# A change to a kernel

A Trainium2 kernel in raw Bass. Each change is traced through the code before it is run; then its result is given, and at the end why.

## The inputs

From the reference program:

~~~python
kernel_name = 'mk_flamingo_gated_d1_seqx_r8_a9c8e6'
~~~

The reference program's inputs, by name, type and shape:

~~~text
x: float32 [16, 128, 256]
ctx_2048: float32 [16, 128, 256]
g_xattn: float32 [1]
g_ffn: float32 [1]
L0_xattn_Wq: float32 [256, 256]
L0_xattn_Wk: float32 [256, 256]
L0_xattn_Wv: float32 [256, 256]
L0_ffn_wq_gate: int32 [704, 256]
L0_ffn_s_gate: float32 [704]
L0_ffn_wq_up: int32 [704, 256]
L0_ffn_s_up: float32 [704]
L0_ffn_wq_down: int32 [256, 704]
L0_ffn_s_down: float32 [256]
~~~

## The kernel

This version passes the check below. Parts that the changes do not touch are left out, as marked.

~~~python
from contextlib import ExitStack
import concourse.bass as bass
from concourse import mybir
ALU = mybir.AluOpType
ACT = mybir.ActivationFunctionType
AX = mybir.AxisListType
F32 = mybir.dt.float32
F32R = mybir.dt.float32r
F16 = mybir.dt.float16
I32 = mybir.dt.int32
P = 128
HD = 8
LN_EPS = 1e-5
RMS_EPS = 1e-6
ZERO_POINT = 128.0
MID_SCALE = 0.375 ** 0.2
START_SCALE = (0.375 * MID_SCALE) ** 0.2
START_BITS = 1594644007.0
RSQRT_STEPS = 9
F32R_INTEGERS = 4096.0
BLOCK = 32
SLOTW = HD + 1
HEADS_PER_OCTET = 8
LOOP = False
def build_program(nc, x, ctx, g_xattn, g_ffn, Wq, Wk, Wv, wq_gate, s_gate, wq_up, s_up, wq_down, s_down, out):
    B, S, D = x.shape
    HID = wq_gate.shape[0]
    H = D // HD
    KC = D // P
    NJ = -(-HID // P)
    LAST = HID - (NJ - 1) * P
    PAIRS = B // 2
    OCTETS = H // HEADS_PER_OCTET
    GROUPS = H // 4
    TOK = 2 * S
    assert S == P and D == 2 * P and H == 32 and B % 2 == 0 and NJ == 6
    def rows(j):
        return P if j < NJ - 1 else LAST
    def place(n):
        region, i, quadrant = (n // 12, n % 12 // 4, n % 4) if n < 24 else (2, (n - 24) // 4, n % 4)
        head = 12 * region + 3 * quadrant + i if region < 2 else 24 + 2 * quadrant + i
        return head, region, quadrant, i
    TASKS = ["turn0", "ffn3", "ffn4", "out0", "stackq0", "stackk0", "qk0", "v0", "ffn5", "y0",
             "turn1", "turn2", "y1", "out1", "stackq1", "stackk1", "qk1", "v1", "ffn0", "ffn1", "ffn2"]
    PREP = {"ffn3": 0, "ffn4": 1, "ffn5": 2, "y0": 3, "turn2": 4, "y1": 5, "ffn0": 6, "ffn1": 7, "ffn2": 8}
    NBANK = 3
    def exists(p, task):
        if task in PREP and p == 0:
            return True
        if task in ("ffn3", "ffn4", "ffn5", "y0", "y1"):
            return 0 <= p - 2 < PAIRS
        if task in ("turn2", "ffn0", "ffn1", "ffn2"):
            return 0 <= p - 1 < PAIRS
        b = 2 * p + int(task[-1])
        ahead = {"out": -1, "sta": 1, "v": 1, "v0": 1, "v1": 1, "tur": 2, "qk0": 2, "qk1": 2}[task[:3]]
        return 0 <= b + ahead < B
    FIRST, FIRST_STEADY, LAST_STEADY = -2, 2, PAIRS - 2
    def use(p, task):
        pos = TASKS.index(task)
        q = p if isinstance(p, int) else FIRST_STEADY
        n = sum(exists(i, t) for i in range(FIRST, q + 1) for k, t in enumerate(TASKS)
                if k % NBANK == pos % NBANK and (i < q or k <= pos))
        return pos % NBANK, n if isinstance(p, int) else n + len(TASKS) // NBANK * (p - FIRST_STEADY)
    def since(v, least):
        return v >= least if isinstance(v, int) else True
    with ExitStack() as stack:
        def sb(name, shape, dt=F32):
            return stack.enter_context(nc.sbuf_tensor(name, shape, dt))
        def sem(name):
            return stack.enter_context(nc.semaphore(name))
        x_all = sb("x_all", [P, B, D])
        ctx_sb = sb("ctx_sb", [P, 2, D])
# ... lines 73 to 92 left out
        ident16 = sb("ident16", [P, P], F16)
        stats = sb("stats", [P, 2, 6])
        mean_var = sb("mean_var", [P, 2, 2])
        xn = sb("xn", [P, 2, D])
        x1n = sb("x1n", [P, 2, D])
# ... lines 98 to 126 left out
        y_sb = sb("y_sb", [P, 2, D])
        score_ps = [stack.enter_context(nc.psum_tensor(f"score_ps{i}", [P, HEADS_PER_OCTET, P], F32)) for i in range(2)]
        pv_ps = stack.enter_context(nc.psum_tensor("pv_ps", [P, 512], F32))
        bank = [stack.enter_context(nc.psum_tensor(f"bank{i}", [P, 512], F32)) for i in range(NBANK)]
# ... lines 131 to 147 left out
        w_max_steps = sem("w_max_steps")
        w_max_turned = sem("w_max_turned")
# ... lines 150 to 157 left out
        stats_ready = sem("stats_ready")
        mean_ready = sem("mean_ready")
        xn_ready = sem("xn_ready")
        stats2_ready = sem("stats2_ready")
        mean2_ready = sem("mean2_ready")
# ... lines 163 to 189 left out
        result_ready = sem("result_ready")
        def tile_of(b):
            if isinstance(b, int):
                return x_all[:, b, :]
            return x_all[:, bass.ds(b, 1), :].rearrange("p a d -> p (a d)")
        def dram_tile(t, b):
            if isinstance(b, int):
                return t[b]
            return t[bass.ds(b, 1)].rearrange("a s d -> (a s) d")
        def head_view(n, part):
            per, first, count = ((3, 0, 8), (2, 24, 4))[part]
            return bass.AP(v_blocks, (n * H + first) * BLOCK,
                           [[2 * H * BLOCK, P], [per * BLOCK, count], [BLOCK + SLOTW, per], [1, HD]])
        def run(eng, iteration, first=FIRST):
            for p in range(first, FIRST_STEADY):
                iteration(p)
            if LOOP:
                with eng.Fori(FIRST_STEADY, LAST_STEADY + 1) as p:
                    iteration(p)
            else:
                for p in range(FIRST_STEADY, LAST_STEADY + 1):
                    iteration(p)
            for p in range(LAST_STEADY + 1, PAIRS + 2):
                iteration(p)
        def here(p, task):
            return exists(p, task) if isinstance(p, int) else True
        def has_tile(p, b):
            return 0 <= b < B if isinstance(p, int) else True
        block = stack.enter_context(nc.Block())
        @block.sync
        def _(sp):
            sp.dma_start(w_raw[:, 0, :, :], Wq.rearrange("(c p) d -> p c d", p=P)).then_inc(w_loaded, 16)
            for c, w in enumerate((Wk, Wv)):
                both = w.rearrange("(p two) d -> p two d", two=2)
                sp.dma_start(w_raw[:, 1:3, c, :], both).then_inc(w_loaded, 16)
            sp.dma_start(x_all[:, 0, :], x[0]).then_inc(x_loaded[0], 16)
            sp.dma_start(ctx_sb[:, 0, :], ctx[0]).then_inc(ctx_loaded[0], 16)
            sp.dma_start(x_all[:, 1, :], x[1]).then_inc(x_loaded[1], 16)
            sp.dma_start(ctx_sb[:, 1, :], ctx[1]).then_inc(ctx_loaded[1], 16)
            sp.dma_start(gates[:, 0:1], g_xattn.rearrange("(a d) -> a d", a=1).to_broadcast([P, 1])).then_inc(small_loaded, 16)
            sp.dma_start(gates[:, 1:2], g_ffn.rearrange("(a d) -> a d", a=1).to_broadcast([P, 1])).then_inc(small_loaded, 16)
            sp.dma_start(down_scale[:], s_down.rearrange("(a d) -> a d", a=1).to_broadcast([P, D])).then_inc(small_loaded, 16)
            full = (NJ - 1) * P
            for k, s in enumerate((s_gate, s_up)):
                with nc.allow_non_contiguous_dma(reason="704 scales, one to a partition"):
                    sp.dma_start(scales[:, k, 0:NJ - 1], s[0:full].rearrange("(j p) -> p j", p=P)).then_inc(small_loaded, 16)
                sp.dma_start(scales[0:LAST, k, NJ - 1:NJ], s[full:HID].rearrange("(p j) -> p j", j=1)).then_inc(small_loaded, 16)
            for k, w in enumerate((wq_gate, wq_up)):
                sp.dma_start(gu_int[:, k, 0:NJ - 1, :], w[0:full, :].rearrange("(j p) d -> p j d", p=P)).then_inc(ffn_w_loaded, 16)
                sp.dma_start(gu_int[0:LAST, k, NJ - 1, :], w[full:HID, :]).then_inc(ffn_w_loaded, 16)
            sp.dma_start(dn_int[:], wq_down.rearrange("(c p) h -> p c h", p=P)).then_inc(ffn_w_loaded, 16)
            sp.dma_start(x_all[:, 2:B, :], x[2:B].rearrange("b p d -> p b d")).then_inc(x_loaded[2], 16)
            def iteration(p):
                for e in range(2):
                    b = 2 * p + e
                    if has_tile(p, b + 1):
                        n = 1 - e
                        k, m = use(p, f"stackk{e}")
                        sp.wait_ge(drained[k], m)
                        if not since(b, 1):
                            sp.wait_ge(km_zeroed, 1)
                        for j in range(4):
                            sp.dma_start(k_masked[BLOCK * j:BLOCK * (j + 1), n, j, :, :],
                                         k_stack[BLOCK * j:BLOCK * (j + 1), n, :, :]).then_inc(km_loaded[n], 16)
                    if has_tile(p, b + 2) and has_tile(p, b + 4):
                        sp.wait_ge(ctx_turned, b + 3)
                        sp.dma_start(ctx_sb[:, e, :], dram_tile(ctx, b + 4)).then_inc(ctx_loaded[e], 16)
                    if e == 0 and (not isinstance(p, int) or p >= 2):
                        for k in range(2):
                            done = 2 * (p - 2) + k
                            sp.wait_ge(result_ready, done + 1)
                            sp.dma_start(dram_tile(out, done), tile_of(done)).then_inc(stored, 16)
            for p in range(FIRST, FIRST_STEADY):
                iteration(p)
            if LOOP:
                with sp.Fori(FIRST_STEADY, PAIRS - 2) as p:
                    iteration(p)
            else:
                for p in range(FIRST_STEADY, PAIRS - 2):
                    iteration(p)
            for p in range(PAIRS - 2, PAIRS + 2):
                iteration(p)
            sp.wait_ge(stored, 16 * B)
        @block.gpsimd
        def _(pool):
            nc.gpsimd.memset(ident[:], 0.0).then_inc(ident_zeroed, 1)
            pool.wait_ge(ident_zeroed, 1)
            nc.gpsimd.affine_select(out=ident[:], in_=ident[:], compare_op=ALU.not_equal, fill=1.0, base=0,
                                    pattern=[[-1, P]], channel_multiplier=1).then_inc(ident_ready, 1)
            pool.wait_ge(ident_ready, 1)
            nc.gpsimd.tensor_copy(ident16[:], ident[:]).then_inc(ident16_ready, 1)
            nc.gpsimd.memset(k_masked[:].bitcast(F32), 0.0).then_inc(km_zeroed, 1)
            nc.gpsimd.memset(v_blocks[:], 0.0).then_inc(v_zeroed, 1)
            pool.wait_ge(v_zeroed, 1)
            for e in range(2):
                v = v_blocks[:, e, 0:24 * BLOCK].rearrange("p (t c) -> p t c", c=3 * BLOCK)
                for i in range(3):
                    nc.gpsimd.memset(v[:, :, i * (BLOCK + SLOTW) + HD:i * (BLOCK + SLOTW) + HD + 1], 1.0)
                w = v_blocks[:, e, 24 * BLOCK:].rearrange("p (t c) -> p t c", c=2 * BLOCK)
                for i in range(2):
                    nc.gpsimd.memset(w[:, :, i * (BLOCK + SLOTW) + HD:i * (BLOCK + SLOTW) + HD + 1], 1.0)
                last = nc.gpsimd.memset(w[:, :, 3 * SLOTW - 1:3 * SLOTW], 1.0)
            last.then_inc(v_ready_ones, 1)
            def split_qk(p, e):
                b = 2 * p + e
                if not has_tile(p, b + 2):
                    return
                pool.wait_ge(qk_hi_ready, b + 3)
                nc.gpsimd.tensor_tensor(qk_parts[:, :, 1, :], qk_unit[:], qk_parts[:, :, 0, :],
                                        ALU.subtract).then_inc(qk_lo_ready, 1)
            def split_hidden(p, q, j):
                n = NJ * (p - q) + j
                pool.wait_ge(h_hi_ready, n + 1)
                r = rows(j)
                nc.gpsimd.tensor_tensor(h_lo[0:r, j, :], hidden[0:r, j % 2, :], h_hi[0:r, j, :].bitcast(F32),
                                        ALU.subtract).then_inc(h_lo_ready, 1)
            def add_attention(p, e):
                b = 2 * p + e - 1
                if has_tile(p, b):
                    k, n = use(p, f"out{e}")
                    pool.wait_ge(drained[k], n)
                    nc.gpsimd.tensor_tensor(tile_of(b), tile_of(b), attn[:], ALU.add).then_inc(x1_ready, 1)
            def add_y(p, e):
                done = 2 * (p - 2) + e
                k, n = use(p, f"y{e}")
                pool.wait_ge(drained[k], n)
                nc.gpsimd.tensor_tensor(y_sb[:, e, :], y_sb[:, e, :], down_scale[:], ALU.mult).then_inc(y_scaled, 1)
                pool.wait_ge(y_scaled, done + 1)
                nc.gpsimd.tensor_tensor(tile_of(done), tile_of(done), y_sb[:, e, :], ALU.add).then_inc(result_ready, 1)
            def real(p, task):
                return here(p, task) and not (isinstance(p, int) and p == 0)
            def iteration(p):
                if real(p, "ffn3"):
                    split_hidden(p, 2, 3)
                    split_hidden(p, 2, 4)
                add_attention(p, 0)
                if real(p, "ffn5"):
                    split_hidden(p, 2, 5)
                split_qk(p, 0)
                if real(p, "y0"):
                    add_y(p, 0)
                    add_y(p, 1)
                add_attention(p, 1)
                if real(p, "ffn0"):
                    split_hidden(p, 1, 0)
                split_qk(p, 1)
                if real(p, "ffn0"):
                    split_hidden(p, 1, 1)
                    split_hidden(p, 1, 2)
            run(pool, iteration)
        @block.scalar
        def _(act):
            for m in range(3):
                act.wait_ge(w_turned, m + 1)
                nc.scalar.copy(w_hi[:, :, m * D:(m + 1) * D],
                               score_ps[m % 2][:, 0:4, :].rearrange("p (k a) n -> p k (a n)", k=KC)
                               ).then_inc(w_hi_ready, 1)
            act.wait_ge(small_loaded, 16 * 7)
            nc.scalar.activation(tanh_gates[:], gates[:], ACT.Tanh).then_inc(tanh_ready, 1)
            def exp_octet(p, e, t):
                b = 2 * p + e
                o = OCTETS * b + t
                if not has_tile(p, b):
                    return
                act.wait_ge(scores_ready, o + 1)
                if since(o, 2):
                    act.wait_ge(pv_done, o - 1)
                nc.scalar.activation(probs[:, t % 2, :], score_ps[t % 2][:].rearrange("p h n -> p (h n)"),
                                     ACT.Exp, scale=float(HD) ** 0.5).then_inc(probs_ready, 1)
            def drain_pv(p, e):
                b = 2 * p + e
                if has_tile(p, b - 1):
                    act.wait_ge(pv_done, OCTETS * b)
                    nc.scalar.copy(o_turned[:, 1 - e, :], pv_ps[:, 0:3 * P]).then_inc(o_turned_ready, 1)
            def drain_v(p, e):
# ... lines 365 to 368 left out
                k, m = use(p, f"v{e}")
                act.wait_ge(filled[k], m)
                if not since(b, 0):
                    act.wait_ge(v_ready_ones, 1)
                src = bank[k][:, 0:24 * HD].rearrange("p (t i d) -> p t i d", i=3, d=HD)
                nc.scalar.copy(head_view(n, 0), src)
                src = bank[k][:, 24 * HD:D].rearrange("p (t i d) -> p t i d", i=2, d=HD)
                nc.scalar.copy(head_view(n, 1), src).then_inc(drained[k], 1)
            def turn_hi(p, e):
                b = 2 * p + e
                if has_tile(p, b + 2):
                    k, m = use(p, f"turn{e}")
                    act.wait_ge(filled[k], m)
                    nc.scalar.copy(xc_hi[:, e, :, :].rearrange("p a n -> p (a n)"), bank[k][:]).then_inc(xc_hi_ready, 1)
            def stack_keys(p, e):
                b = 2 * p + e
                if has_tile(p, b + 1):
                    k, m = use(p, f"stackk{e}")
                    act.wait_ge(filled[k], m)
                    nc.scalar.copy(k_stack[:, 1 - e, :, :].rearrange("p g n -> p (g n)"),
                                   bank[k][:].bitcast(F16)).then_inc(drained[k], 1)
            def square(p, e):
                b = 2 * p + e
                if has_tile(p, b + 2):
                    k, m = use(p, f"qk{e}")
                    act.wait_ge(filled[k], m)
                    if since(b, -1):
                        act.wait_ge(sums_ready, b + 2)
                    nc.scalar.activation(squares[:], bank[k][:], ACT.Square).then_inc(squares_ready, 1)
                    if since(b, -1):
                        act.wait_ge(unit_ready, b + 2)
                    nc.scalar.copy(qk_raw[:].rearrange("p h d -> p (h d)"), bank[k][:]).then_inc(drained[k], 1)
            def normalize(p, e):
                b = 2 * p + e + 3
                if has_tile(p, b):
                    act.wait_ge(norm_bias_ready, b + 1)
                    nc.scalar.activation(xn[:, 1 - e, :], tile_of(b), ACT.Identity, bias=norm_bias[:, 0:1],
                                         scale=root_y[:, 2 * H:2 * H + 1]).then_inc(xn_ready, 1)
            def normalize2(p, e):
                b = 2 * p + e - 1
                if has_tile(p, b):
                    act.wait_ge(norm_bias_ready, b + 5)
                    nc.scalar.activation(x1n[:, 1 - e, :], tile_of(b), ACT.Identity, bias=norm_bias[:, 1:2],
                                         scale=root_y[:, 2 * H + 1:2 * H + 2]).then_inc(x1n_ready, 1)
            def drain_y(p, e):
                task = f"y{e}"
                if not here(p, task):
                    return
                k, m = use(p, task)
                if isinstance(p, int) and p == 0:
                    prep(task, k, m)
                    return
                done = 2 * (p - 2) + e
                act.wait_ge(filled[k], m)
                if since(done, 2):
                    act.wait_ge(result_ready, done - 1)
                nc.scalar.copy(y_sb[:, e, :], bank[k][:, 0:D]).then_inc(drained[k], 1)
            def tanh_chunk(p, q, j):
                task = f"ffn{j}"
                if not here(p, task):
                    return
                k, m = use(p, task)
                if isinstance(p, int) and p == 0:
                    prep(task, k, m)
                    return
                n = NJ * (p - q) + j
                act.wait_ge(filled[k], m)
                if since(n, 2):
                    act.wait_ge(silu2_ready, n - 1)
                r = rows(j)
                nc.scalar.activation(tanh_g[0:r, j % 2, :], bank[k][0:r, 0:TOK], ACT.Tanh,
                                     scale=half_gate[0:r, j:j + 1]).then_inc(tanh_g_ready, 1)
            def prep(task, k, m):
                part = PREP[task]
                act.wait_ge(filled[k], m)
                if part < NJ:
                    nc.scalar.copy(gu_hi[:, part, :, :, 0:rows(part)],
# ... lines 446 to 452 left out
            def turn2_hi(p):
                if not here(p, "turn2"):
                    return
                k, m = use(p, "turn2")
                if isinstance(p, int) and p == 0:
                    prep("turn2", k, m)
                    return
                act.wait_ge(filled[k], m)
                nc.scalar.copy(x2_hi[:].rearrange("p c n -> p (c n)"), bank[k][:]).then_inc(x2_hi_ready, 1)
            def iteration(p):
                first = isinstance(p, int) and p == 0
                if first:
                    act.wait_ge(scale_steps, 2)
                exp_octet(p, 0, 0)
                drain_pv(p, 0)
                turn_hi(p, 0)
                tanh_chunk(p, 2, 3)
                tanh_chunk(p, 2, 4)
                exp_octet(p, 0, 1)
                stack_keys(p, 0)
                square(p, 0)
                exp_octet(p, 0, 2)
                drain_v(p, 0)
                tanh_chunk(p, 2, 5)
                exp_octet(p, 0, 3)
                normalize2(p, 0)
                normalize(p, 0)
                drain_y(p, 0)
                exp_octet(p, 1, 0)
                drain_pv(p, 1)
                turn_hi(p, 1)
                turn2_hi(p)
                drain_y(p, 1)
                exp_octet(p, 1, 1)
                stack_keys(p, 1)
                square(p, 1)
                exp_octet(p, 1, 2)
                drain_v(p, 1)
                tanh_chunk(p, 1, 0)
                exp_octet(p, 1, 3)
                normalize2(p, 1)
                normalize(p, 1)
                tanh_chunk(p, 1, 1)
                tanh_chunk(p, 1, 2)
            run(act, iteration)
        @block.vector
        def _(dve):
            nc.vector.memset(mean_var[:], 1.0)
            nc.vector.memset(root_in[:], 1.0)
            nc.vector.memset(weight_max[:], 0.0)
            for m in range(3):
                dve.wait_ge(w_hi_ready, m + 1)
                nc.vector.tensor_tensor(w_lo[:, :, m * D:(m + 1) * D],
                                        score_ps[m % 2][:, 0:4, :].rearrange("p (k a) n -> p k (a n)", k=KC),
                                        w_hi[:, :, m * D:(m + 1) * D].bitcast(F32), ALU.subtract).then_inc(w_lo_ready, 1)
            def statistics(p, e):
                b = 2 * p + e + 3
                if not has_tile(p, b):
                    return
                if isinstance(b, int) and b <= 2:
                    dve.wait_ge(x_loaded[b], 16)
                nc.vector.bn_stats(stats[:, 0, :], tile_of(b)).then_inc(stats_ready, 1)
            def mean(p, e):
                b = 2 * p + e + 3
                if has_tile(p, b):
                    dve.wait_ge(stats_ready, b + 1)
                    nc.vector.bn_aggr(mean_var[:, 0, :], stats[:, 0, :]).then_inc(mean_ready, 1)
            def mean2(p, e):
                b = 2 * p + e - 1
                if has_tile(p, b):
                    dve.wait_ge(stats2_ready, b + 1)
                    nc.vector.bn_aggr(mean_var[:, 1, :], stats[:, 1, :]).then_inc(mean2_ready, 1)
            def has_roots(p, b):
                return -3 <= b <= B if isinstance(p, int) else True
            def root_inputs(p, e):
                b = 2 * p + e
                if not has_roots(p, b):
                    return
                if has_tile(p, b + 2):
                    dve.wait_ge(sums_ready, b + 3)
                    nc.vector.tensor_scalar(root_in[:, 0:2 * H], sums[:], HD * RMS_EPS, None, ALU.add)
                if has_tile(p, b + 3):
                    dve.wait_ge(mean_ready, b + 4)
                if has_tile(p, b - 1):
                    dve.wait_ge(mean2_ready, b)
                nc.vector.tensor_scalar(root_in[:, 2 * H:], mean_var[:, :, 1], LN_EPS, None,
                                        ALU.add).then_inc(root_in_ready, 1)
            def root(p, e, first, last):
                b = 2 * p + e
                if not has_roots(p, b):
                    return
                for step in range(first, last):
                    if step == 0:
                        dve.wait_ge(root_in_ready, b + 4)
                        if since(b, -2):
                            dve.wait_ge(xn_ready, min(b + 3, B) if isinstance(b, int) else b + 3)
                        if since(b, 2):
                            dve.wait_ge(x1n_ready, b - 1)
                        bits = nc.vector.tensor_scalar(root_y[:].bitcast(I32), root_in[:].bitcast(I32), -0.5, START_BITS, ALU.mult, ALU.add)
                        bits.then_inc(root_steps, 1)
                        continue
                    dve.wait_ge(root_steps, RSQRT_STEPS * (b + 3) + step)
                    scale = START_SCALE if step <= 4 else MID_SCALE
                    k = (step - 1) % 4
                    if k == 0:
                        ins = nc.vector.tensor_tensor(root_xy[:], root_in[:], root_y[:], ALU.mult)
                    elif k == 1:
                        ins = nc.vector.tensor_tensor(root_v[:], root_xy[:], root_y[:], ALU.mult)
                    elif k == 2:
                        ins = nc.vector.scalar_tensor_tensor(out=root_p[:], in0=root_v[:], scalar=-10 / 3 * scale ** 2,
                                                             in1=root_v[:], op0=ALU.add, op1=ALU.mult)
                    else:
                        ins = nc.vector.scalar_tensor_tensor(out=root_y[:], in0=root_p[:], scalar=5 * scale ** 4,
                                                             in1=root_y[:], op0=ALU.add, op1=ALU.mult)
                    ins.then_inc(root_steps, 1)
            def bias(p, e):
                b = 2 * p + e
                if has_roots(p, b):
                    dve.wait_ge(root_steps, RSQRT_STEPS * (b + 4))
                    nc.vector.scalar_tensor_tensor(out=norm_bias[:], in0=mean_var[:, :, 0], scalar=-1.0, in1=root_y[:, 2 * H:],
                                                   op0=ALU.mult, op1=ALU.mult).then_inc(norm_bias_ready, 1)
            def turn_lo(p, e):
                b = 2 * p + e
                if has_tile(p, b + 2):
                    k, m = use(p, f"turn{e}")
                    dve.wait_ge(filled[k], m)
                    dve.wait_ge(xc_hi_ready, b + 3)
                    nc.vector.tensor_tensor(xc_lo[:, e, :, :].rearrange("p a n -> p (a n)"), bank[k][:],
                                            xc_hi[:, e, :, :].rearrange("p a n -> p (a n)").bitcast(F32),
                                            ALU.subtract).then_inc(drained[k], 1)
            def sum_squares(p, e):
                b = 2 * p + e
                if has_tile(p, b + 2):
                    dve.wait_ge(squares_ready, b + 3)
                    nc.vector.tensor_reduce(sums[:], squares[:].rearrange("p (h d) -> p h d", d=HD), AX.X,
                                            ALU.add).then_inc(sums_ready, 1)
            def qk_norm(p, e):
# ... lines 590 to 594 left out
                dve.wait_ge(drained[k], m)
                if since(b, -1):
                    dve.wait_ge(qk_lo_ready, b + 2)
                nc.vector.tensor_tensor(qk_unit[:], qk_raw[:],
                                        root_y[:, 0:2 * H].unsqueeze(2).to_broadcast([P, 2 * H, HD]),
                                        ALU.mult).then_inc(unit_ready, 1)
            def qk_upper(p, e):
                b = 2 * p + e
                if not has_tile(p, b + 2):
                    return
                dve.wait_ge(unit_ready, b + 3)
                if since(b, -1):
                    k, m = use(p, f"stackk{e}")
                    dve.wait_ge(filled[k], m)
                nc.vector.tensor_copy(qk_parts[:, :, 0, :], qk_unit[:]).then_inc(qk_hi_ready, 1)
            def qk_double(p, e):
                b = 2 * p + e
                if not has_tile(p, b + 1):
                    return
                dve.wait_ge(qk_lo_ready, b + 2)
                words = qk_parts[:].rearrange("p h a d -> p h (a d)").bitcast(F32)
                W = HD // 2
                nc.vector.tensor_copy(words[:, 0:H, 2 * W:4 * W], words[:, 0:H, 0:2 * W])
                nc.vector.tensor_copy(words[:, H:2 * H, 2 * W:3 * W], words[:, H:2 * H, W:2 * W])
                nc.vector.tensor_copy(words[:, H:2 * H, 3 * W:4 * W], words[:, H:2 * H, 0:W]).then_inc(qk_parts_ready, 1)
            def stack_queries(p, e):
                b = 2 * p + e
                if has_tile(p, b + 1):
                    k, m = use(p, f"stackq{e}")
                    dve.wait_ge(filled[k], m)
                    nc.vector.tensor_copy(q_stack[:, 1 - e, :, :].rearrange("p g n -> p (g n)"),
                                          bank[k][:].bitcast(F16)).then_inc(drained[k], 1)
            def out_reciprocal(p, e):
                b = 2 * p + e - 1
                if has_tile(p, b):
                    k, m = use(p, f"out{e}")
                    dve.wait_ge(filled[k], m)
                    nc.vector.reciprocal(inv_den[:], out_slots(k)[:, :, :, HD]).then_inc(inv_den_ready, 1)
            def out_slots(k):
                blocks = bank[k][:, 0:3 * P].rearrange("p (t c) -> p t c", c=BLOCK)
                return blocks[:, :, 0:3 * SLOTW].rearrange("p t (i c) -> p t i c", c=SLOTW)
            def gate_reciprocal(p, e):
                b = 2 * p + e - 1
                if has_tile(p, b):
                    dve.wait_ge(inv_den_ready, b + 1)
                    nc.vector.tensor_scalar(gated_inv[:], inv_den[:], tanh_gates[:, 0:1], None,
                                            ALU.mult).then_inc(gated_inv_ready, 1)
            def out_divide(p, e):
                b = 2 * p + e - 1
                if not has_tile(p, b):
                    return
                k, m = use(p, f"out{e}")
                dve.wait_ge(gated_inv_ready, b + 1)
                if since(b, 1):
                    dve.wait_ge(x1_ready, b)
                for t0, t1, per, h0 in ((0, 8, 3, 0), (8, 12, 2, 24)):
                    dst = attn[:, h0 * HD:(h0 + (t1 - t0) * per) * HD].rearrange("p (t i d) -> p t i d", i=per, d=HD)
                    last = nc.vector.tensor_tensor(dst, out_slots(k)[:, t0:t1, 0:per, 0:HD],
                                                   gated_inv[:, t0:t1, 0:per].unsqueeze(3).to_broadcast([P, t1 - t0, per, HD]),
                                                   ALU.mult)
                last.then_inc(drained[k], 1)
            def statistics2(p, e):
                b = 2 * p + e - 1
                if has_tile(p, b):
                    dve.wait_ge(x1_ready, b + 1)
                    nc.vector.bn_stats(stats[:, 1, :], tile_of(b)).then_inc(stats2_ready, 1)
            def gate(p, q, j):
                task = f"ffn{j}"
                if not here(p, task):
                    return
                k, m = use(p, task)
                if isinstance(p, int) and p == 0:
                    prep(task, k, m)
                    return
                n = NJ * (p - q) + j
                r = rows(j)
                if isinstance(n, int) and n == 0:
                    dve.wait_ge(scale_steps, 5)
                dve.wait_ge(tanh_g_ready, n + 1)
                nc.vector.scalar_tensor_tensor(out=silu2[0:r, j % 2, :], in0=tanh_g[0:r, j % 2, :], scalar=1.0,
                                               in1=bank[k][0:r, 0:TOK], op0=ALU.add, op1=ALU.mult).then_inc(silu2_ready, 1)
            def up(p, q, j):
                task = f"ffn{j}"
                if not here(p, task) or isinstance(p, int) and p == 0:
                    return
                k, m = use(p, task)
                n = NJ * (p - q) + j
                r = rows(j)
                dve.wait_ge(silu2_ready, n + 1)
                if since(n, 2):
                    dve.wait_ge(h_lo_ready, n - 1)
                nc.vector.scalar_tensor_tensor(out=hidden[0:r, j % 2, :], in0=silu2[0:r, j % 2, :], scalar=scales[0:r, 2, j:j + 1],
                                               in1=bank[k][0:r, TOK:2 * TOK], op0=ALU.mult, op1=ALU.mult).then_inc(drained[k], 1)
            def upper(p, q, j):
                task = f"ffn{j}"
                if not here(p, task) or isinstance(p, int) and p == 0:
                    return
                k, m = use(p, task)
                r = rows(j)
                dve.wait_ge(drained[k], m)
                nc.vector.tensor_copy(h_hi[0:r, j, :], hidden[0:r, j % 2, :]).then_inc(h_hi_ready, 1)
# ... lines 696 to 710 left out
            def turn2_lo(p):
                if not here(p, "turn2"):
                    return
                k, m = use(p, "turn2")
                if isinstance(p, int) and p == 0:
                    prep("turn2", k, m)
                    return
                dve.wait_ge(filled[k], m)
                dve.wait_ge(x2_hi_ready, p)
                nc.vector.tensor_tensor(x2_lo[:].rearrange("p c n -> p (c n)"), bank[k][:],
                                        x2_hi[:].rearrange("p c n -> p (c n)").bitcast(F32),
                                        ALU.subtract).then_inc(drained[k], 1)
            def prep_y(p, e):
                if isinstance(p, int) and p == 0:
                    prep(f"y{e}", *use(p, f"y{e}"))
# ... lines 726 to 741 left out
            def widest_weight():
                dve.wait_ge(w_converted, 1)
                nc.vector.tensor_reduce(weight_max[:, 0:1], gu_raw[:, :, 0:NJ - 1, :], AX.XYZ, ALU.max, apply_absolute_value=True)
                nc.vector.tensor_reduce(weight_max[0:LAST, 1:2], gu_raw[0:LAST, :, NJ - 1, :], AX.XY, ALU.max, apply_absolute_value=True)
                nc.vector.tensor_reduce(weight_max[:, 2:3], dn_raw[:], AX.XY, ALU.max, apply_absolute_value=True).then_inc(w_max_steps, 1)
                dve.wait_ge(w_max_steps, 1)
                nc.vector.tensor_reduce(weight_max[:, 3:4], weight_max[:, 0:3], AX.X, ALU.max).then_inc(w_max_steps, 1)
                dve.wait_ge(w_max_turned, 1)
                nc.vector.tensor_reduce(wide_max[:], pv_ps[0:1, 0:P], AX.X, ALU.max).then_inc(w_max_steps, 1)
                dve.wait_ge(w_max_steps, 3)
                nc.vector.tensor_scalar(wide[:], wide_max[:], F32R_INTEGERS, None, ALU.is_gt).then_inc(w_max_steps, 1)
            def roots(p, e, q, j):
                root_inputs(p, e)
                root(p, e, 0, 1)
                gate(p, q, j)
                root(p, e, 1, 2)
                up(p, q, j)
                root(p, e, 2, 3)
                upper(p, q, j)
                root(p, e, 3, 9)
                bias(p, e)
                qk_norm(p, e)
                qk_upper(p, e)
            def iteration(p):
                turn_lo(p, 0)
                qk_double(p, 0)
                gate(p, 2, 3)
                statistics(p, 0)
                up(p, 2, 3)
                mean(p, 0)
                gate(p, 2, 4)
                upper(p, 2, 3)
                up(p, 2, 4)
                out_reciprocal(p, 0)
                upper(p, 2, 4)
                gate_reciprocal(p, 0)
                stack_queries(p, 0)
                out_divide(p, 0)
                sum_squares(p, 0)
                statistics2(p, 0)
                mean2(p, 0)
                roots(p, 0, 2, 5)
                prep_y(p, 0)
                turn_lo(p, 1)
                qk_double(p, 1)
                turn2_lo(p)
                statistics(p, 1)
                prep_y(p, 1)
                mean(p, 1)
                out_reciprocal(p, 1)
                gate_reciprocal(p, 1)
                stack_queries(p, 1)
                out_divide(p, 1)
                sum_squares(p, 1)
                statistics2(p, 1)
                mean2(p, 1)
                roots(p, 1, 1, 0)
                gate(p, 1, 1)
                up(p, 1, 1)
                gate(p, 1, 2)
                upper(p, 1, 1)
                up(p, 1, 2)
                upper(p, 1, 2)
                if isinstance(p, int) and p == -1:
                    scale_setup()
                    convert_weights()
                    widest_weight()
            run(dve, iteration)
        @block.tensor
        def _(pe):
            pe.wait_ge(ident_ready, 1)
# ... lines 813 to 820 left out
            def claim(p, task):
                k, m = use(p, task)
                if since(m, 2):
                    pe.wait_ge(drained[k], m - 1)
                return k
            def scores(p, e, t):
                b = 2 * p + e
                if not has_tile(p, b):
                    return
                o = OCTETS * b + t
                if t == 0:
                    k, m = use(p, "stackq0") if e else use(p - 1, "stackq1")
                    pe.wait_ge(drained[k], m)
                    pe.wait_ge(km_loaded[e], 64 * (p + 1))
                if isinstance(o, int) and o == 0:
                    pe.wait_ge(w_lo_ready, 3)
                if since(o, 2):
                    pe.wait_ge(probs_ready, o - 1)
                for s in range(HEADS_PER_OCTET):
                    h = place(HEADS_PER_OCTET * t + s)[0]
                    last = nc.tensor.matmul(score_ps[t % 2][:, s, :], k_masked[:, e, h % 4, h // 4, :],
                                            q_stack[:, e, h // 4, :], start=True, stop=True)
                last.then_inc(scores_ready, 1)
            def weigh(p, e, t):
                b = 2 * p + e
                o = OCTETS * b + t - 1
                e, t = (e, t - 1) if t else (1 - e, OCTETS - 1)
                b = b if t < OCTETS - 1 else b - 1
                if not has_tile(p, b):
                    return
                pe.wait_ge(probs_ready, o + 1)
                if t == 0:
                    pe.wait_ge(v_ready_of(p, b, e)[0], v_ready_of(p, b, e)[1])
                    if since(b, 1):
                        pe.wait_ge(o_turned_ready, b)
                for s in range(HEADS_PER_OCTET):
                    h, region, quadrant, i = place(HEADS_PER_OCTET * t + s)
                    last = nc.tensor.matmul(pv_ps[BLOCK * quadrant:BLOCK * (quadrant + 1), region * P:(region + 1) * P],
                                            v_blocks[:, e, h * BLOCK:(h + 1) * BLOCK],
                                            probs[:, t % 2, s * P:(s + 1) * P],
                                            start=(i == 0), stop=(i == (2 if region < 2 else 1)),
                                            tile_position=(0, BLOCK * quadrant))
                last.then_inc(pv_done, 1)
            def v_ready_of(p, b, e):
                if e == 0:
                    k, m = use(p - 1, "v1")
                    return drained[k], m
                k, m = use(p, "v0")
                return drained[k], m
            def turn(p, e):
                b = 2 * p + e
                if not has_tile(p, b + 2):
                    return
                k = claim(p, f"turn{e}")
                pe.wait_ge(ctx_loaded[e], 16 * (p + 2))
                for c in range(KC):
                    last = nc.tensor.transpose(bank[k][:, (KC + c) * P:(KC + c + 1) * P], ctx_sb[:, e, c * P:(c + 1) * P], ident[:])
                last.then_inc(ctx_turned, 1)
                pe.wait_ge(xn_ready, b + 3)
                for c in range(KC):
                    last = nc.tensor.transpose(bank[k][:, c * P:(c + 1) * P], xn[:, e, c * P:(c + 1) * P], ident[:])
                last.then_inc(filled[k], 1)
# ... lines 883 to 890 left out
            def queries_keys(p, e):
                b = 2 * p + e
                if not has_tile(p, b + 2):
                    return
                k = claim(p, f"qk{e}")
                j, m = use(p, f"turn{e}")
                pe.wait_ge(drained[j], m)
                if isinstance(b, int) and b == -2:
                    pe.wait_ge(w_lo_ready, 3)
                project(bank[k][:, 0:D], e, 0, 0)
                project(bank[k][:, D:2 * D], e, 1, 1).then_inc(filled[k], 1)
            def values(p, e):
                b = 2 * p + e
                if not has_tile(p, b + 1):
                    return
                k = claim(p, f"v{e}")
                project(bank[k][:, 0:D], 1 - e, 1, 2).then_inc(filled[k], 1)
            def stacks(p, e):
                b = 2 * p + e
                if not has_tile(p, b + 1):
                    return
                if isinstance(b, int) and b == -1:
                    pe.wait_ge(ident16_ready, 1)
                for name in ("stackq", "stackk"):
                    k = claim(p, f"{name}{e}")
                    if name == "stackq":
                        pe.wait_ge(qk_parts_ready, b + 2)
                    dst = bank[k][:].bitcast(F16)
                    for g in range(GROUPS):
                        h = 4 * g + (0 if name == "stackq" else H)
                        src = qk_parts[:, h:h + 4, :, :].rearrange("p h a d -> p (h a d)")
                        last = nc.tensor.transpose(dst[:, g * P:(g + 1) * P], src, ident16[:])
                    last.then_inc(filled[k], 1)
            def out_rows(p, e):
                b = 2 * p + e
                if not has_tile(p, b - 1):
                    return
                k = claim(p, f"out{e}")
                pe.wait_ge(o_turned_ready, b)
                for r in range(3):
                    last = nc.tensor.transpose(bank[k][:, r * P:(r + 1) * P], o_turned[:, 1 - e, r * P:(r + 1) * P], ident[:])
                last.then_inc(filled[k], 1)
# ... lines 933 to 960 left out
            def chunk(p, j, wide_weights):
                task = f"ffn{j}"
                if not here(p, task):
                    return
                if isinstance(p, int) and p == 0:
                    return prep(task)
                k = claim(p, task)
                if j == 0:
                    i, m = use(p, "turn2")
                    pe.wait_ge(drained[i], m)
                r = rows(j)
                for a in range(2):
                    n = 0
                    for c in range(KC):
                        for w, xx in products(wide_weights, gu_hi, gu_lo, x2_hi, x2_lo):
                            n += 1
                            last = nc.tensor.matmul(bank[k][0:r, a * TOK:(a + 1) * TOK], w[:, j, a, c, 0:r], xx[:, c, :],
                                                    start=(n == 1), stop=(n == (4 if wide_weights else 2) * KC))
                last.then_inc(filled[k], 1)
            def products(wide_weights, w_upper, w_lower, upper, lower):
                pairs = [(w_upper, upper), (w_upper, lower)]
                return pairs + [(w_lower, upper), (w_lower, lower)] if wide_weights else pairs
            def down(p, e, wide_weights):
                task = f"y{e}"
                if not here(p, task):
                    return
                if isinstance(p, int) and p == 0:
                    return prep(task)
                k = claim(p, task)
                n = 0
                for j in range(NJ):
                    if e == 0 and j >= 3:
                        pe.wait_ge(h_lo_ready, NJ * (p - 2) + j + 1)
                    r = rows(j)
                    for w, hh in products(wide_weights, dn_hi, dn_lo, h_hi, h_lo):
                        n += 1
                        last = nc.tensor.matmul(bank[k][:, 0:D], hh[0:r, j, e * P:(e + 1) * P], w[0:r, j, :],
                                                start=(n == 1), stop=(n == (4 if wide_weights else 2) * NJ))
                last.then_inc(filled[k], 1)
            def iteration(p, wide_weights=False):
                scores(p, 0, 0)
                weigh(p, 0, 0)
                turn(p, 0)
                chunk(p, 3, wide_weights)
                chunk(p, 4, wide_weights)
                scores(p, 0, 1)
                out_rows(p, 0)
                stacks(p, 0)
                queries_keys(p, 0)
                weigh(p, 0, 1)
                scores(p, 0, 2)
                values(p, 0)
                chunk(p, 5, wide_weights)
                weigh(p, 0, 2)
                scores(p, 0, 3)
                down(p, 0, wide_weights)
                weigh(p, 0, 3)
                scores(p, 1, 0)
                weigh(p, 1, 0)
                turn(p, 1)
                turn2(p)
                down(p, 1, wide_weights)
                scores(p, 1, 1)
                out_rows(p, 1)
                stacks(p, 1)
                queries_keys(p, 1)
                weigh(p, 1, 1)
                scores(p, 1, 2)
                values(p, 1)
                chunk(p, 0, wide_weights)
                weigh(p, 1, 2)
                scores(p, 1, 3)
                chunk(p, 1, wide_weights)
                chunk(p, 2, wide_weights)
                weigh(p, 1, 3)
            for p in range(FIRST, 1):
                iteration(p)
                if p == -1:
                    pe.wait_ge(w_max_steps, 2)
                    nc.tensor.transpose(pv_ps[0:1, 0:P], weight_max[:, 3:4], ident[:]).then_inc(w_max_turned, 1)
            pe.wait_ge(w_max_steps, 4)
            any_wide = pe.alloc_register("any_wide")
            pe.reg_load(any_wide, wide[:])
            with pe.If_ne(any_wide, 0):
                run(pe, lambda p: iteration(p, True), 1)
            with pe.Else():
                run(pe, lambda p: iteration(p, False), 1)
INPUTS = ["x", "ctx_2048", "g_xattn", "g_ffn", "L0_xattn_Wq", "L0_xattn_Wk", "L0_xattn_Wv", "L0_ffn_wq_gate",
          "L0_ffn_s_gate", "L0_ffn_wq_up", "L0_ffn_s_up", "L0_ffn_wq_down", "L0_ffn_s_down"]
def kernel(**inputs):
    import numpy as np
    import concourse.bacc as bacc
    from concourse.bass_utils import run_bass_kernel_spmd
    nc = bacc.Bacc("TRN2", target_bir_lowering=False, num_devices=1)
    arrays, args = {}, []
    for name in INPUTS:
        a = np.ascontiguousarray(inputs[name])
        arrays[f"{name}_dram"] = a
        args.append(nc.dram_tensor(f"{name}_dram", a.shape, mybir.dt.from_np(a.dtype), kind="ExternalInput").ap())
    x = arrays["x_dram"]
    args.append(nc.dram_tensor("out_dram", x.shape, mybir.dt.from_np(x.dtype), kind="ExternalOutput").ap())
# ... lines 1062 to 1065 left out
~~~

## The check

Each version is built for the chip and then run in the instruction-level simulator with its race detector on. The run must end, and the outputs must be finite and agree with the reference within bounds. A version can fail by a data race, a semaphore race, a deadlock, NaN or inf, wrong values, a read of memory that it has not written, or a refusal by the build. The simulator fills memory that was never written with NaN and refuses most reads of bytes that still belong to an earlier tile.

## Change 1, to the kernel above

~~~diff
--- before.py
+++ after.py
@@ -21,7 +21,7 @@
 BLOCK = 32
 SLOTW = HD + 1
 HEADS_PER_OCTET = 8
-LOOP = False
+LOOP = True
 def build_program(nc, x, ctx, g_xattn, g_ffn, Wq, Wk, Wv, wq_gate, s_gate, wq_up, s_up, wq_down, s_down, out):
     B, S, D = x.shape
     HID = wq_gate.shape[0]
@@ -54,7 +54,7 @@
         b = 2 * p + int(task[-1])
         ahead = {"out": -1, "sta": 1, "v": 1, "v0": 1, "v1": 1, "tur": 2, "qk0": 2, "qk1": 2}[task[:3]]
         return 0 <= b + ahead < B
-    FIRST, FIRST_STEADY, LAST_STEADY = -2, 2, PAIRS - 2
+    FIRST, FIRST_STEADY, LAST_STEADY = -2, 2, PAIRS - 3
     def use(p, task):
         pos = TASKS.index(task)
         q = p if isinstance(p, int) else FIRST_STEADY
@@ -257,7 +257,7 @@
                     if e == 0 and (not isinstance(p, int) or p >= 2):
                         for k in range(2):
                             done = 2 * (p - 2) + k
-                            sp.wait_ge(result_ready, done + 1)
+                            sp.wait_ge(result_ready, done + 3)
                             sp.dma_start(dram_tile(out, done), tile_of(done)).then_inc(stored, 16)
             for p in range(FIRST, FIRST_STEADY):
                 iteration(p)
@@ -290,6 +290,8 @@
                     nc.gpsimd.memset(w[:, :, i * (BLOCK + SLOTW) + HD:i * (BLOCK + SLOTW) + HD + 1], 1.0)
                 last = nc.gpsimd.memset(w[:, :, 3 * SLOTW - 1:3 * SLOTW], 1.0)
             last.then_inc(v_ready_ones, 1)
+            nc.gpsimd.memset(y_sb[:, 0, :], 0.0).then_inc(result_ready, 1)
+            nc.gpsimd.memset(y_sb[:, 1, :], 0.0).then_inc(result_ready, 1)
             def split_qk(p, e):
                 b = 2 * p + e
                 if not has_tile(p, b + 2):
@@ -420,8 +422,7 @@
                     return
                 done = 2 * (p - 2) + e
                 act.wait_ge(filled[k], m)
-                if since(done, 2):
-                    act.wait_ge(result_ready, done - 1)
+                act.wait_ge(result_ready, done + 1)
                 nc.scalar.copy(y_sb[:, e, :], bank[k][:, 0:D]).then_inc(drained[k], 1)
             def tanh_chunk(p, q, j):
                 task = f"ffn{j}"
@@ -775,8 +776,8 @@
                 out_reciprocal(p, 0)
                 upper(p, 2, 4)
                 gate_reciprocal(p, 0)
+                out_divide(p, 0)
                 stack_queries(p, 0)
-                out_divide(p, 0)
                 sum_squares(p, 0)
                 statistics2(p, 0)
                 mean2(p, 0)
@@ -790,8 +791,8 @@
                 mean(p, 1)
                 out_reciprocal(p, 1)
                 gate_reciprocal(p, 1)
+                out_divide(p, 1)
                 stack_queries(p, 1)
-                out_divide(p, 1)
                 sum_squares(p, 1)
                 statistics2(p, 1)
                 mean2(p, 1)
@@ -1005,16 +1006,16 @@
                 chunk(p, 4, wide_weights)
                 scores(p, 0, 1)
                 out_rows(p, 0)
+                weigh(p, 0, 1)
                 stacks(p, 0)
                 queries_keys(p, 0)
-                weigh(p, 0, 1)
                 scores(p, 0, 2)
+                weigh(p, 0, 2)
                 values(p, 0)
                 chunk(p, 5, wide_weights)
-                weigh(p, 0, 2)
                 scores(p, 0, 3)
+                weigh(p, 0, 3)
                 down(p, 0, wide_weights)
-                weigh(p, 0, 3)
                 scores(p, 1, 0)
                 weigh(p, 1, 0)
                 turn(p, 1)
@@ -1022,17 +1023,17 @@
                 down(p, 1, wide_weights)
                 scores(p, 1, 1)
                 out_rows(p, 1)
+                weigh(p, 1, 1)
                 stacks(p, 1)
                 queries_keys(p, 1)
-                weigh(p, 1, 1)
                 scores(p, 1, 2)
+                weigh(p, 1, 2)
                 values(p, 1)
                 chunk(p, 0, wide_weights)
-                weigh(p, 1, 2)
                 scores(p, 1, 3)
+                weigh(p, 1, 3)
                 chunk(p, 1, wide_weights)
                 chunk(p, 2, wide_weights)
-                weigh(p, 1, 3)
             for p in range(FIRST, 1):
                 iteration(p)
                 if p == -1:
~~~

### Trace

1. Hunks, in order:
   - `LOOP = True`: emits `Fori` on all engines.
   - `LAST_STEADY` becomes `PAIRS - 3`: last looped trip.
   - SP waits `result_ready, done + 3`.
   - Pool adds two memsets of `y_sb`, each incrementing `result_ready`.
   - `drain_y` waits `result_ready, done + 1` unconditionally.
   - DVE: `out_divide` moves ahead of `stack_queries`, both halves.
   - PE: `weigh(p,e,1..3)` each move earlier, touching `pv_ps`, `probs`, `pv_done`.

2. Loop bounds. `run` uses `Fori(2, LAST_STEADY + 1)` = `Fori(2, PAIRS - 2)`; its tail starts at `PAIRS - 2`. SP already uses `PAIRS - 2`, so all queues have equal trips. Does a symbolic trip exceed the tiles, now that `has_tile` returns True? The furthest tile is `2 * p + e + 3`; at p = PAIRS-3, e = 1 it is B-2. SP's `b + 4` is B-1. Both are inside x and ctx. At p = PAIRS-2 the furthest tile would have been B, and that trip is now unrolled with integer guards.

3. Do symbolic counts from `use` match? It takes the count at p = 2 and adds 21/3 = 7 per trip. All 21 tasks exist from p = 2 to PAIRS-3, so each bank gains 7. The awkward one is `use(p - 1, "stackq1")` at p = 2, giving count(2) - 7. Bank 2 holds ffn4, stackk0, ffn5, turn2, stackq1, v1, ffn2. Between stackq1 at p = 1 and at p = 2 come v1 and ffn2 (both exist at p = 1), then ffn4, stackk0, ffn5, turn2, stackq1: seven. For `v1`: ffn2, then six at p = 2, again seven. Exact.

4. `since` is True for a symbolic value; does any looped wait start wrong? At p = 2, b >= 3, o >= 16 and chunk n >= 3, so every threshold is met except `since(done, 2)`: done = 0 would have meant waiting for -1. That is the line replaced. The other integer-only branches (`km_zeroed`, `prep`, `x_loaded`, first waits) belong to p < 2. `min(b + 3, B)` reduces to b+3 for b <= B-5.

5. `result_ready` now starts with two increments. `drain_y` for done = 0 waits 1, for done = 1 waits 2, for done = 2 waits 3, meaning one real result, done 0. That is the previous user of the same `y_sb` half, as the old `done - 1` meant. SP for done = 0 waits 3, the first real result; the last, B-1, waits B+2, and B+2 increments exist. All incrementers are on Pool. Could the memset overwrite drained data? ACT writes half 0 only after the first memset's increment and half 1 after the second's. Pool's `add_y` waits for `drained`, hence after ACT. The FP32 SBUF memset is legal on GpSimd, which the Trainium skill lists memset for.

6. `out_divide` earlier: it needs `gated_inv_ready` and `x1_ready, b`, from `add_attention` of the previous tile. Pool reaches that after splits needing only `upper` calls already issued on DVE, and `add_y` needing earlier `down` work. No need leads to `stack_queries`. Out0 is in bank 0 and stackq0 in bank 1; out1 bank 1, stackq1 bank 2. Each bank keeps its own order of increments, and qk's claim waits for the out drain. PE claims stackq without needing `out_divide`.

7. `weigh` earlier, as a cycle question. `weigh(p,0,1)` needs exp octet 0 and `o_turned_ready >= b`; ACT gets both before `stack_keys`, the second from `weigh(p,0,0)`. `weigh(p,0,2)` needs octet 1, whose ACT predecessors are tanh 3 and 4, already filled by PE. `weigh(p,0,3)` needs octet 2, behind `stack_keys` and `square`; `stacks` and `queries_keys` precede it on PE. Neither needs `values`, chunk 5 or `down`.

8. Second half: `weigh(p,1,1)` needs v0 drained and `drain_pv(p,1)`. ACT first passes normalizations and `drain_y(p,0)`, fed by chunk 5 and `down(p,0)`, both earlier on PE. `weigh(p,1,2)` needs `turn`, `turn2` and `down(p,1)`, all earlier. `weigh(p,1,3)` needs octet 2, behind keys and square but ahead of `drain_v` and tanh 0. No cycle.

9. Does moving them disturb data? The relative order of `weigh` calls is unchanged, so `pv_ps` starts and `pv_done` values are unchanged. Exp o still waits for o-1 finished octets before reusing its `probs` slot. `drain_v` overwrites the half last read in `weigh(p,e,0)`, before `values` on the same PE queue. The Trainium skill states that matmuls complete in order.

10. Dynamic addresses appear only through `tile_of` and `dram_tile`, one tile wide, with the partition dimension intact. Bodies of `prep`, `turn2`, `project` and parts of `drain_v` and `qk_norm` are left out. Whether the builder has registers for all expressions is not shown.

11. No fault follows from printed lines. The riskiest new access is the first ACT write of `y_sb` over the new memset, closed by `act.wait_ge(result_ready, done + 1)`. The forecast is a pass, with residual risk in the looped build.

Verdict before the run: it passes the check (chance of passing: 77 in 100).

### Result

The version failed with a data race.

~~~text
PsumBankConflict: PSUM bank conflict (core 0): PE WRITE(pv_ps) and the earlier DVE READ(pv_ps) both use PSUM bank 4, partitions 0-31, and nothing orders them: the earlier instruction is DVE instruction #74 and engine PE is only synchronized with DVE instructions through #73.
Prior Instruction I-1173 : DVE TensorReduce wait:S[w_max_turned]>=1 out=[dt.float32@wide_max_set:[[1, 1], [1, 1]]] in=[dt.float32@pv_ps_set:[[512, 1], [1, 128]]] op=AluOpType.max axis=AxisListType.X  update:S[w_max_steps]++1
Current Instruction I-2257 :  PE Matmult wait:S[drained2]>=2 out=[dt.float32@pv_ps_set:[[512, 32], [1, 128]]] in=[dt.float32@probs_set:[[2048, 128], [1, 128]], dt.float32@v_blocks_set:[[2048, 128], [1, 32]]] start_tensor_calc=True stop_tensor_calc=False tile_size=(128, 32) tile_position=(0, 0) 
~~~

## Trying a fix

The message pairs DVE #74, the `wide_max` TensorReduce that reads `pv_ps` and raises `w_max_steps` to 3, with PE's first `weigh` matmul, which waits `drained2>=2`. PE waited only for 2, before its transpose; its wait for 4 follows iteration 0. Previously `stacks(0, 0)` came first: its `qk_parts_ready` wait of 2 needs `qk_double(0, 0)`, which follows `widest_weight` on DVE. Moving `weigh(p, 0, 1)` above `stacks` removed that order; at p = 0 `out_rows` does nothing. Step 9 compared `weigh` calls only with each other. PE must wait for step 3 before tile 0's first write. Inside `weigh` the wait keeps the new order and holds back only that write. No other printed DVE read of `pv_ps` exists.

~~~diff
--- before.py
+++ after.py
@@ -852,4 +852,6 @@
                 pe.wait_ge(probs_ready, o + 1)
                 if t == 0:
+                    if isinstance(b, int) and b == 0:
+                        pe.wait_ge(w_max_steps, 3)
                     pe.wait_ge(v_ready_of(p, b, e)[0], v_ready_of(p, b, e)[1])
                     if since(b, 1):
~~~

The third `w_max_steps` increment comes from the reduce itself, so the matmul now follows the read. PE has already issued the transpose that the reduce awaits, so no cycle arises. The fourth increment waits for three on DVE, after the counted ones, so it is no semaphore race. `b` is the integer 0 only in iteration 0, outside the loop. The remaining risk is the looped build and left-out lines, which the first fault may have hidden. Chance of passing: 77 in 100.

The patched version passed the check.

The pass confirms that the wait for 3 orders the write after the reduce; the patched version was not run on a chip. The patch cures the fault and keeps the early `weigh`. "holds back only that write" is false: PE's later instructions queue behind it. Step 9 also treated `probs` and `v_blocks`, not `weigh` calls "only". Right after the transpose, the wait would also hold `scores(0, 0, 0)`. At p = 0 only `out_rows(0, 0)` does nothing; `out_rows(0, 1)` transposes tile 0. No hunk is proven alone.

## Why change 1 failed

The rule comes from the PSUM page of the Trainium skill: accesses by two engines to one bank and quadrant need an order between them. Before the change `queries_keys(0, 0)` also protected the write: it waited for turn0's drain, which `turn_lo(0, 0)` posts after the reduce. On a chip, overlap would raise `PSUM_COLLISION`, and an early write would corrupt `wide_max`; whether the timing gets there is not run.

The trace in hindsight. Step 9 asked "Does moving them disturb data?" and looked at `weigh` calls, `probs` and `v_blocks`, as if attention alone used `pv_ps`. The printed `widest_weight` and the PE transpose into `pv_ps[0:1, 0:P]` show another user.

Step 7 gave `weigh(p,0,1)` a wait on `o_turned_ready >= b`, obtained from `weigh(p,0,0)`. At p = 0 neither exists: `since(b, 1)` is false, and `weigh(0, 0, 0)` returns because its tile is -1. Steps 7 and 8 tested the moves for cycles only; they never listed which DVE increments the delayed `stacks` and `queries_keys` had supplied.

Running p = 0 by hand over the printed PE order would have left `w_max_steps` 2 as the last wait reaching that part of DVE's stream. PE's `prep` is not printed, and the message shows that it adds no later one. Step 11 called the `y_sb` access the riskiest, and it is not the one reported; its "No fault follows from printed lines" passed over the printed reduce and the moved `weigh`. Apart from this fault, step 6 said that Pool's splits need only `upper` calls; `split_qk` waits for `qk_upper`, which DVE has also issued earlier, so its conclusion is not affected.

To carry over. When a call moves ahead of others on its queue, list the waits it no longer inherits, and check on every kind of trip, the first included, that its PSUM accesses are still ordered against each access by another engine to the same bank and quadrant, one-time setup reads included.
